# A change to a kernel

A Trainium2 kernel in Tile for eight cores. Each change is traced through the code before it is run; then its result is given, and at the end why.

## The inputs

From the reference program:

~~~python
kernel_name = 'mk_conv_seq_d2_conv_nchw256_12f591'
~~~

The reference program's inputs, by name, type and shape, before any split over the cores:

~~~text
x: bfloat16 [32, 256, 56, 56]
L0_conv_u: bfloat16 [256, 256]
L0_conv_clampVal: bfloat16 [256]
L1_conv_w_conv1: bfloat16 [256, 256]
L1_conv_g1: bfloat16 [256]
L1_conv_b1: bfloat16 [256]
L1_conv_w_dr: bfloat16 [128, 256]
L1_conv_b_dr: bfloat16 [128]
L1_conv_g_dr: bfloat16 [128]
L1_conv_be_dr: bfloat16 [128]
L1_conv_g_row: bfloat16 [128]
L1_conv_be_row: bfloat16 [128]
L1_conv_w_row: bfloat16 [128, 4, 128]
L1_conv_b_row: bfloat16 [512]
L1_conv_w_fc: bfloat16 [256, 512]
L1_conv_b_fc: bfloat16 [256]
~~~

## The kernel

This version passes the check below.

~~~python
from concourse import bass, mybir
from concourse.libnrt import PhysicalAddress, get_dma_mask_from_physical, logical_to_physical_core_id
from concourse.masks import make_identity
AF = mybir.ActivationFunctionType
OP = mybir.AluOpType
AX = mybir.AxisListType
F32 = mybir.dt.float32
BF = mybir.dt.bfloat16
F16 = mybir.dt.float16
NB = 4
HW = 3136
CH = 448
NTOK = 32 * HW
BN = 1.0 / (1.0 + 1e-5) ** 0.5
GROUPS = [(0, 2), (2, 2), (4, 2), (6, 1)]
SEG = HW // 8
TT = 98
STAGES = [(0, s, 2) for s in range(0, 8, 2)] + [(b, s, 4) for b in range(1, NB) for s in (0, 4)]
O1S = 1.0 / 16
DS = 1.0 / 128
SMIN = 2.0 ** -7
ACT_X = [(2, 1)]
DVE_RUNS = [(0, 0, 0), (0, 1, 1), (1, 0, 1), (1, 1, 1), (3, 0, 1)]
P1_ORDER = (
    "R000 R010 M000 R001 R011 M010 E000 M011 E010 R002 R012 M001 E011 M012 E001 D010 M002 E012 M013 E002 "
    "R10- D000 S000 A010 E013 M003 S010 R11- E003 D011 A000 S001 T1010 M100 T2010 D001 A011 M101 E100 "
    "T1000 M110 E101 T1011 M111 A001 D100 R20- E110 M102 T2001 E111 M112 T1001 U0 R21- M103 E102 D110 "
    "S111 E112 S011 M113 E103 U1 S200 A100 E113 U2 R30- M200 D101 A110 T1100 M201 E200 D111 M210 T2100 "
    "A101 E201 M211 T1110 U3 A111 D200 M213 T2110 E210 S110 E211 T1101 M202 E213 T1111 D210 M212 A200 "
    "R31- E202 M203 S101 T1200 E203 U4 M302 E212 D201 T2200 A210 M300 E302 D211 M301 A201 T1210 E300 M310 "
    "U5 T2210 E301 M311 A211 D300 T1201 M303 E310 S201 T2201 E311 S100 T1211 A300 D310 M312 T2211 E303 "
    "M313 E312 T1300 S300 E313 D301 S310 A310 T2300 S301 T1310 D311 A301 S311 Z0 T2310 D312 Z1 A311 T1301 "
    "P A312 T1311 T2311 T1312 T2312 "
)
def input_shard_spec():
    return {"x": (None, None, ("core_a", "core_b", "hbm"), None)}
def kernel(tc, ins, outs):
    nc = tc.nc
    out = outs[0]
    xv = ins["x"].rearrange("(b s) (h p) r c -> b h p s (r c)", s=8, p=128)
    ov = out.rearrange("(b s) (h p) (k r) c -> b k p h s (r c)", s=8, p=128, k=8)
    def col2(v):
        return v.rearrange("(h p) -> p h", p=128)
    with (
        tc.sbuf_pool(name="const", bufs=1) as cp,
        tc.sbuf_pool(name="big", bufs=1) as bp,
        tc.sbuf_pool(name="xp", bufs=4) as xp,
    ):
        mine1 = cp.tile([128, 7], F32, name="mine1")
        ev1 = cp.tile([128, 8, 7], F32, name="ev1")
        mine2 = cp.tile([128, 2], F32, name="mine2")
        ev2 = cp.tile([128, 8, 2], F32, name="ev2")
        p_sb = bp.tile([128, 2, NB, HW], F32, name="p_sb")
        q_sb = bp.tile([128, 2, NB, HW], F16, name="q_sb")
        land = p_sb[:].rearrange("p a b c -> p (a b c)").bitcast(BF).rearrange("p (s h c) -> p s h c", h=2, c=HW)
        qf = q_sb[:].rearrange("p a b c -> p (a b c)").bitcast(F32)
        junk = [qf[:, 0:896], qf[:, 896:1792]]
        yv = q_sb[:].bitcast(BF)
        u_sb = cp.tile([128, 2, 256], BF, name="u_sb")
        nc.scalar.dma_start(out=u_sb[:], in_=ins["L0_conv_u"].rearrange("(t p) o -> p t o", p=128))
        warm = cp.tile([128, 1], F32, name="warm")
        nc.vector.memset(warm[:], 0.0)
        nc.scalar.activation(out=warm[:], in_=warm[:], func=AF.Sigmoid)
        setup = tc.sbuf_pool(name="setup", bufs=1)
        sp = setup.__enter__()
        w1_sb = sp.tile([128, 2, 256], BF, name="w1_sb")
        wdr_sb = sp.tile([128, 256], BF, name="wdr_sb")
        wrow_sb = sp.tile([128, 4, 128], BF, name="wrow_sb")
        wfc_sb = sp.tile([128, 2, 128, 4], BF, name="wfc_sb")
        vecs = sp.tile([128, 16], BF, name="vecs")
        rows = sp.tile([128, 3, 128], BF, name="rows")
        g1b = sp.tile([128, 256], BF, name="g1b")
        idb = cp.tile([128, 128], BF, name="idb")
        idh = cp.tile([128, 128], F16, name="idh")
        make_identity(nc, idb[:])
        nc.gpsimd.tensor_copy(out=idh[:], in_=idb[:])
        idf = sp.tile([128, 128], F32, name="idf")
        def split3(dst, src, tmp):
            nc.vector.tensor_copy(out=dst[:, :, 0], in_=src)
            nc.vector.tensor_tensor(out=tmp, in0=src, in1=dst[:, :, 0], op=OP.subtract)
            nc.vector.tensor_copy(out=dst[:, :, 1], in_=tmp)
            nc.vector.tensor_tensor(out=dst[:, :, 2], in0=tmp, in1=dst[:, :, 1], op=OP.subtract)
        def load_rows(q):
            for i, key in enumerate(("L1_conv_b_dr", "L1_conv_g_dr", "L1_conv_be_dr")):
                q.dma_start(out=rows[:, i, :], in_=ins[key][:].unsqueeze(0).to_broadcast([128, 128]))
            q.dma_start(out=g1b[:], in_=ins["L1_conv_g1"][:].unsqueeze(0).to_broadcast([128, 256]))
        def load_weights(q):
            with nc.allow_non_contiguous_dma("small vectors"):
                for key, c0, n in (("L0_conv_clampVal", 0, 2), ("L1_conv_g1", 2, 2), ("L1_conv_b1", 4, 2),
                                   ("L1_conv_g_dr", 6, 1), ("L1_conv_g_row", 7, 1), ("L1_conv_be_row", 8, 1),
                                   ("L1_conv_b_fc", 9, 2), ("L1_conv_b_row", 11, 4)):
                    v = ins[key]
                    q.dma_start(out=vecs[:, c0:c0 + n], in_=col2(v) if n == 2 else v.rearrange("(p j) -> p j", p=128))
            q.dma_start(out=w1_sb[:], in_=ins["L1_conv_w_conv1"].rearrange("(t p) o -> p t o", p=128))
            q.dma_start(out=wdr_sb[:], in_=ins["L1_conv_w_dr"][:, :])
            q.dma_start(out=wrow_sb[:], in_=ins["L1_conv_w_row"][:, :, :])
            q.dma_start(out=wfc_sb[:], in_=ins["L1_conv_w_fc"].rearrange("(t p) (c j) -> p t c j", p=128, j=4))
        pay = [cp.tile([128, 5, n], F32, name=f"pay{k}") for k, (_, _, n) in enumerate(STAGES)]
        evg = [cp.tile([128, 8, 5, n], F32, name=f"evg{k}") for k, (_, _, n) in enumerate(STAGES)]
        with tc.collective(replica_groups=[list(range(8))], shared_outs=[ev1[:], ev2[:], p_sb[:]] + [e[:] for e in evg],
                           sems=32 + len(STAGES)) as cc:
            s_ag1, s_ag2 = cc.sems[:2]
            s_cr = cc.sems[2:4]
            s_arr = [cc.sems[4 + 7 * i:11 + 7 * i] for i in range(4)]
            s_g = cc.sems[32:]
            in_order = {mybir.EngineType.PE, mybir.EngineType.Activation, mybir.EngineType.DVE, mybir.EngineType.Pool}
            ms = tc.manual_schedule(engines=in_order)
            ms.__enter__()
            ssum = cp.tile([128, 2, 8], F32, name="ssum")
            mx = cp.tile([128, 2, 2, 16], F32, name="mx")
            nc.vector.memset(mx[:], -3.0e38)
            nc.vector.memset(ssum[:], 0.0)
            pone_cm = tc.psum_pool(name="pone", bufs=1)
            pone = pone_cm.__enter__()
            ps1_cm = tc.psum_pool(name="ps1", bufs=3)
            ps1 = ps1_cm.__enter__()
            racc = [pone.tile([128, 512], F32, name=f"qacc{m}") for m in range(2)]
            xt = {}
            XH = [(0, 1176), (1176, 1960), (1960, HW)]
            xq = q_sb[:].rearrange("p a b c -> p (a b c)").bitcast(BF).rearrange("p (s c) -> p s c", c=HW)
            for i, (b, h) in enumerate((b, h) for b in range(NB) for h in range(2)):
                xt[b, h] = xp.tile([128, HW], BF, name="xt")[:] if i < 4 else xq[:, i]
                if i >= 2:
                    nc.sync.dma_start(out=xt[b, h].rearrange("p (s c) -> p s c", c=SEG), in_=xv[b, h])
                if i == 1:
                    for c1, c2 in XH:
                        for k in range(2):
                            nc.sync.dma_start(out=xt[0, k][:, c1:c2].rearrange("p (s c) -> p s c", c=SEG), in_=xv[0, k][:, c1 // SEG:c2 // SEG])
            load_rows(nc.sync)
            load_weights(nc.sync)
            def relu_x(b, h, part):
                c1, c2 = (0, HW) if part is None else XH[part]
                v = xt[b, h][:, c1:c2]
                if (b, h) in ACT_X:
                    i = [t for t in ACT_X if t[1] == h].index((b, h))
                    i = 1 + 3 * i + (part or 0)
                    nc.scalar.activation(out=v, in_=v, func=AF.Relu, accum_out=ssum[:, h, i:i + 1])
                else:
                    nc.vector.tensor_scalar(out=v, in0=v, scalar1=0.0, scalar2=None, op0=OP.max)
            def keep_warm(pool, name, n):
                ps = pool.tile([128, 512], F32, name=name)
                for _ in range(n):
                    nc.tensor.matmul(ps[:], idb[:], u_sb[:].rearrange("p a b -> p (a b)"), start=True, stop=True)
            nd = [0]
            slots = {}
            def slot(kind, m):
                i = slots.get((kind, m), 0)
                slots[(kind, m)] = i + 1
                return mx[:, kind, m, i:i + 1]
            ps_of, d_of = {}, {}
            def mms(b, m, gi):
                c0, n = GROUPS[gi]
                ps = ps_of[b, m, gi] = ps1.tile([128, 2, 512], F32, name="ps")
                for j in range(n):
                    for k in range(2):
                        nc.tensor.matmul(
                            ps[:, j, :CH], u_sb[:, k, m * 128:(m + 1) * 128],
                            xt[b, k][:, (c0 + j) * CH:(c0 + j + 1) * CH],
                            start=(k == 0), stop=(k == 1))
            def evac(b, m, gi):
                c0, n = GROUPS[gi]
                ps = ps_of.pop((b, m, gi))
                dst = p_sb[:, m, b, c0 * CH:(c0 + n) * CH].rearrange("p (j c) -> p j c", c=CH)
                if (b, m, gi // 2) in DVE_RUNS:
                    nc.vector.tensor_scalar(out=dst, in0=ps[:, :n, :CH], scalar1=0.0, scalar2=None, op0=OP.add, op1=OP.max,
                                            accum_out=slot(0, m))
                else:
                    nc.scalar.copy(out=dst, in_=ps[:, :n, :CH])
            def run_of(b, m, ri):
                r0, w = ([(0, 896), (1792, 448), (2688, 224)] if (b, m) == (NB - 1, 1) else [(0, 896), (1792, 672)])[ri]
                return r0, w, p_sb[:, m, b, r0:r0 + w], p_sb[:, m, b, r0 + w:r0 + 2 * w]
            def diff(b, m, ri):
                r0, w, pa, pb_ = run_of(b, m, ri)
                d = d_of[b, m, ri] = qf[:, 896 * (2 + nd[0] % 5):][:, 0:w]
                nd[0] += 1
                nc.gpsimd.tensor_tensor(out=d, in0=pb_, in1=pa, op=OP.subtract)
            def relu_d(b, m, ri):
                d = d_of[b, m, ri]
                nc.scalar.activation(out=d, in_=d, func=AF.Relu)
            def run_min(b, m, ri):
                r0, w, pa, pb_ = run_of(b, m, ri)
                nc.vector.tensor_tensor_reduce(out=junk[0][:, 0:w], in0=d_of[b, m, ri], in1=pb_, scale=1.0, scalar=-3.0e38,
                                               op0=OP.subtract, op1=OP.max, accum_out=slot(1, m))
            def run_max(b, m, ri):
                r0, w, pa, pb_ = run_of(b, m, ri)
                nc.vector.tensor_tensor_reduce(out=junk[1][:, 0:w], in0=pa, in1=d_of[b, m, ri], scale=1.0, scalar=-3.0e38,
                                               op0=OP.add, op1=OP.max, accum_out=slot(0, m))
            pe_x = {h: [(b, h) for b in range(NB) if (b, h) not in ACT_X] for h in range(2)}
            sums = {h: [t for t in P1_ORDER.split() if t[0] == "S" and t[2] == str(h)] for h in range(2)}
            def sum_x(b, h, part):
                tok = f"S{b}{h}{part}"
                js = range(4) if part == 0 else range(4, 7)
                for j in js:
                    nc.tensor.matmul(racc[h][:, :CH], idb[:], xt[b, h][:, j * CH:(j + 1) * CH],
                                     start=(tok == sums[h][0] and j == js[0]), stop=(tok == sums[h][-1] and j == js[-1]))
            srow_ = sp.tile([128, 128], F32, name="srow_")
            s1b = sp.tile([128, 256], F32, name="s1b")
            bd = cp.tile([128, 128], F32, name="bd")
            vf = cp.tile([128, 16], F32, name="vf")
            b1c = vf[:, 4:6]
            berow = vf[:, 8:9]
            brow = vf[:, 11:15]
            cv4 = cp.tile([128, 2, 2], F32, name="cv4")
            ncv4 = cp.tile([128, 2, 2], F32, name="ncv4")
            c1024 = cp.tile([128, 2], F32, name="c1024")
            def small(i):
                if i == 0:
                    nc.gpsimd.tensor_scalar(out=srow_[:], in0=rows[:, 1], scalar1=BN, scalar2=None, op0=OP.mult)
                elif i == 1:
                    nc.gpsimd.tensor_scalar(out=s1b[:], in0=g1b[:], scalar1=BN * O1S, scalar2=None, op0=OP.mult)
                elif i == 2:
                    nc.gpsimd.tensor_tensor(out=bd[:], in0=rows[:, 0], in1=srow_[:], op=OP.mult)
                elif i == 3:
                    nc.gpsimd.tensor_tensor(out=bd[:], in0=bd[:], in1=rows[:, 2], op=OP.add)
                elif i == 4:
                    nc.gpsimd.tensor_scalar(out=bd[:], in0=bd[:], scalar1=-DS, scalar2=None, op0=OP.mult)
                else:
                    nc.gpsimd.tensor_copy(out=vf[:, 0:15], in_=vecs[:, 0:15])
                    for j in range(2):
                        nc.gpsimd.tensor_copy(out=cv4[:, j], in_=vecs[:, 0:2])
                    nc.gpsimd.tensor_scalar(out=ncv4[:], in0=cv4[:], scalar1=-1.0, scalar2=None, op0=OP.mult)
                    nc.gpsimd.memset(c1024[:], 1024.0)
                    nc.gpsimd.tensor_copy(out=idf[:], in_=idb[:])
            qj = cp.tile([128, CH], BF, name="qj")
            def sum_out(h):
                nc.scalar.activation(out=qj[:], in_=racc[h][:, :CH], func=AF.Identity, accum_out=ssum[:, h, 0:1])
            tmp2 = cp.tile([128, 2], F32, name="tmp2")
            mloc = cp.tile([128, 2], F32, name="mloc")
            mp = mine1[:, 4:7].bitcast(BF).rearrange("p (h i) -> p h i", i=3)
            def mean_parts():
                nc.gpsimd.tensor_tensor(out=ssum[:, :, 4:8], in0=ssum[:, :, 4:8], in1=ssum[:, :, 0:4], op=OP.add)
                nc.gpsimd.tensor_tensor(out=ssum[:, :, 6:8], in0=ssum[:, :, 6:8], in1=ssum[:, :, 4:6], op=OP.add)
                nc.gpsimd.tensor_tensor(out=mloc[:], in0=ssum[:, :, 6], in1=ssum[:, :, 7], op=OP.add)
                nc.gpsimd.tensor_scalar(out=mloc[:], in0=mloc[:], scalar1=1.0 / NTOK, scalar2=None, op0=OP.mult)
                nc.gpsimd.tensor_copy(out=mp[:, :, 0], in_=mloc[:])
                nc.gpsimd.tensor_tensor(out=tmp2[:], in0=mloc[:], in1=mp[:, :, 0], op=OP.subtract)
                nc.gpsimd.tensor_copy(out=mp[:, :, 1], in_=tmp2[:])
                nc.gpsimd.tensor_tensor(out=mp[:, :, 2], in0=tmp2[:], in1=mp[:, :, 1], op=OP.subtract)
            wz = p_sb[:, 1, NB - 1, 0:256].bitcast(BF)
            nc.vector.memset(wz, 0.0)
            ps = ps1.tile([128, 2, 512], F32, name="ps")
            for _ in range(7):
                nc.tensor.matmul(ps[:, 0, :], wz[:, 0:128], wz, start=True, stop=True)
            steps = {"R": relu_x, "M": mms, "E": evac, "D": diff, "A": relu_d, "T1": run_min, "T2": run_max, "S": sum_x,
                     "U": small, "Z": sum_out, "P": mean_parts}
            for tok in P1_ORDER.split():
                kind = tok[:2] if tok[0] == "T" else tok[0]
                steps[kind](*[None if c == "-" else int(c) for c in tok[len(kind):]])
            S_row = sp.tile([128, 128], F32, name="S_row")
            S_inv = sp.tile([128, 128], F32, name="S_inv")
            nc.vector.tensor_reduce(out=mine1[:, 0:4], in_=mx[:].rearrange("p a b c -> p (a b) c"), axis=AX.X, op=OP.max)
            inc1 = cc.remote_dma_broadcast_einops(ev1[:], mine1[:], remote_sem=s_ag1, repeat="R p f -> S p R f")
            nc.vector.scalar_tensor_tensor(out=S_row[:], in0=srow_[:], scalar=-1.0, in1=srow_[:], op0=OP.mult, op1=OP.max)
            nc.vector.tensor_scalar(out=S_row[:], in0=S_row[:], scalar1=SMIN, scalar2=None, op0=OP.max)
            nc.vector.reciprocal(out=S_inv[:], in_=S_row[:])
            ps1_cm.__exit__(None, None, None)
            psml_cm = tc.psum_pool(name="psml", bufs=2)
            psml = psml_cm.__enter__()
            pbig_cm = tc.psum_pool(name="pbig", bufs=4)
            pbig = pbig_cm.__enter__()
            uT = sp.tile([128, 2, 256], BF, name="uT")
            for ct in range(2):
                pt = psml.tile([128, 256], BF, name="psm")
                for ot in range(2):
                    nc.tensor.transpose(pt[:, ot * 128:(ot + 1) * 128], u_sb[:, ot, ct * 128:(ct + 1) * 128], idb[:])
                nc.scalar.copy(out=uT[:, ct], in_=pt[:])
            w1T = sp.tile([128, 2, 256], BF, name="w1T")
            for ot in range(2):
                pt = psml.tile([128, 256], BF, name="psm")
                for t in range(2):
                    nc.tensor.transpose(pt[:, t * 128:(t + 1) * 128], w1_sb[:, t, ot * 128:(ot + 1) * 128], idb[:])
                nc.scalar.copy(out=w1T[:, ot], in_=pt[:])
            A0 = sp.tile([128, 2, 256], F32, name="A0")
            for ct in range(2):
                pt = psml.tile([128, 256], F32, name="psm")
                for ot in range(2):
                    nc.tensor.matmul(pt[:], u_sb[:, ot, ct * 128:(ct + 1) * 128], w1T[:, ot], start=(ot == 0), stop=(ot == 1))
                nc.scalar.copy(out=A0[:, ct], in_=pt[:])
            wdT = sp.tile([128, 2, 128], BF, name="wdT")
            pt = psml.tile([128, 256], BF, name="psm")
            for t in range(2):
                nc.tensor.transpose(pt[:, t * 128:(t + 1) * 128], wdr_sb[:, t * 128:(t + 1) * 128], idb[:])
            nc.scalar.copy(out=wdT[:].rearrange("p t j -> p (t j)"), in_=pt[:])
            wfT = cp.tile([128, 4, 256], BF, name="wfT")
            def fc_weights(js):
                for j in js:
                    pt = psml.tile([128, 256], BF, name="psm")
                    for t in range(2):
                        nc.tensor.transpose(pt[:, t * 128:(t + 1) * 128], wfc_sb[:, t, :, j], idb[:])
                    nc.scalar.copy(out=wfT[:, j], in_=pt[:])
            s1c = cp.tile([128, 2], F32, name="s1c")
            nc.gpsimd.tensor_scalar(out=s1c[:], in0=vf[:, 2:4], scalar1=BN * O1S, scalar2=None, op0=OP.mult)
            nc.gpsimd.tensor_scalar(out=b1c, in0=b1c, scalar1=O1S, scalar2=None, op0=OP.mult)
            gm = sp.tile([128, 2], F32, name="gm")
            nc.gpsimd.tensor_scalar(out=gm[:, 0:1], in0=vf[:, 6:7], scalar1=BN, scalar2=None, op0=OP.mult)
            nc.vector.scalar_tensor_tensor(out=gm[:, 0:1], in0=gm[:, 0:1], scalar=-1.0, in1=gm[:, 0:1], op0=OP.mult, op1=OP.max)
            nc.vector.tensor_scalar(out=gm[:, 0:1], in0=gm[:, 0:1], scalar1=SMIN, scalar2=None, op0=OP.max)
            nc.vector.scalar_tensor_tensor(out=gm[:, 1:2], in0=vf[:, 7:8], scalar=BN / (HW * DS * DS), in1=gm[:, 0:1], op0=OP.mult, op1=OP.mult)
            sg = sp.tile([128, 128], F32, name="sg")
            wdrT = cp.tile([128, 2, 128], F16, name="wdrT")
            dTs = [cp.tile([TT, 4, 132], F16, name=f"dT{i}") for i in range(3)]
            wrp = cp.tile([128, 4, 128], F32, name="wrp")
            zb = cp.tile([128, 2], F32, name="zb")
            for dT in dTs:
                nc.gpsimd.memset(dT[:, :, 128:129], 1.0)
            fc_weights(range(4))
            rsum = sp.tile([128, 4], F32, name="rsum")
            for j in range(4):
                nc.scalar.activation(out=qj[:, 0:128], in_=wrow_sb[:, j], func=AF.Identity, accum_out=rsum[:, j:j + 1])
            keep_warm(psml, "psm", 4)
            cc.wait_inc(s_ag1, inc1, acquire=[ev1[:]])
            parts = ev1[:, :, 4:7].bitcast(BF).rearrange("p r (h i) -> p r h i", i=3)
            off = psml.tile([128, 2, 32], F32, name="psm")
            for m in range(2):
                for k in range(2):
                    nc.tensor.matmul(off[:, m, 0:24].rearrange("p (r i) -> p r i", i=3), u_sb[:, k, m * 128:(m + 1) * 128],
                                     parts[:, :, k, :], start=(k == 0), stop=(k == 1))
            keep_warm(psml, "psm", 8)
            gM = cp.tile([128, 4], F32, name="gM")
            nc.vector.tensor_reduce(out=gM[:], in_=ev1[:].rearrange("p r f -> p f r")[:, 0:4], axis=AX.X, op=OP.max)
            offs = cp.tile([128, 2], F32, name="offs")
            nc.vector.tensor_reduce(out=offs[:], in_=off[:, :, 0:24], axis=AX.X, op=OP.add)
            dm = cp.tile([128, 2, 2], F32, name="dm")
            nc.vector.tensor_tensor(out=dm[:, 0], in0=gM[:, 0:2], in1=offs[:], op=OP.subtract)
            nc.vector.tensor_tensor(out=dm[:, 1], in0=gM[:, 2:4], in1=offs[:], op=OP.add)
            nc.vector.tensor_tensor(out=dm[:], in0=dm[:], in1=cv4[:], op=OP.min)
            nc.vector.tensor_tensor(out=dm[:], in0=dm[:], in1=ncv4[:], op=OP.max)
            rng = cp.tile([128, 2], F32, name="rng")
            nc.vector.tensor_tensor(out=rng[:], in0=dm[:, 0], in1=dm[:, 1], op=OP.add)
            nc.vector.scalar_tensor_tensor(out=rng[:], in0=rng[:], scalar=0.0, in1=rng[:], op0=OP.is_equal, op1=OP.add)
            inv = cp.tile([128, 2], F32, name="inv")
            scl = cp.tile([128, 2], F32, name="scl")
            nc.vector.tensor_scalar(out=inv[:], in0=rng[:], scalar1=1.0 / 255.0, scalar2=None, op0=OP.mult)
            nc.vector.reciprocal(out=scl[:], in_=inv[:])
            qb = cp.tile([128, 2], F32, name="qb")
            nc.vector.tensor_tensor(out=qb[:], in0=dm[:, 1], in1=offs[:], op=OP.subtract)
            nc.vector.tensor_tensor(out=qb[:], in0=qb[:], in1=scl[:], op=OP.mult)
            nc.vector.tensor_tensor(out=qb[:], in0=qb[:], in1=c1024[:], op=OP.add)
            rb = sp.tile([128, 4], F32, name="rb")
            rbt = sp.tile([128, 4], F32, name="rbt")
            rbs = sp.tile([128, 4, 3], BF, name="rbs")
            def logit_constants():
                nc.gpsimd.tensor_scalar(out=rb[:], in0=rsum[:], scalar1=berow, scalar2=None, op0=OP.mult)
                nc.gpsimd.tensor_tensor(out=rb[:], in0=rb[:], in1=brow, op=OP.add)
                nc.gpsimd.tensor_copy(out=rbs[:, :, 0], in_=rb[:])
                nc.gpsimd.tensor_tensor(out=rbt[:], in0=rb[:], in1=rbs[:, :, 0], op=OP.subtract)
                nc.gpsimd.tensor_copy(out=rbs[:, :, 1], in_=rbt[:])
                nc.gpsimd.tensor_tensor(out=rbs[:, :, 2], in0=rbt[:], in1=rbs[:, :, 1], op=OP.subtract)
            qacc = [pone.tile([128, 512], F32, name=f"qacc{m}") for m in range(2)]
            mq3 = cp.tile([128, 1], F32, name="mq3")
            qj2 = xp.tile([128, HW], BF, name="xt")[:]
            def clip(v):
                nc.vector.tensor_scalar(out=v, in0=v, scalar1=1024.0, scalar2=1279.0, op0=OP.max, op1=OP.min)
            def clip_sum(b, m):
                dst = q_sb[:, m, b]
                if (b, m) == (0, 0):
                    clip(dst[:, 5 * CH:])
                    clip(dst[:, 0:3 * CH])
                    clip(dst[:, 3 * CH:5 * CH])
                    order = (5, 6, 0, 1, 2, 3, 4)
                else:
                    clip(dst)
                    order = range(7)
                if (b, m) != ACT_Q:
                    for i, j in enumerate(order):
                        nc.tensor.matmul(qacc[m][:, :CH], idh[:], dst[:, j * CH:(j + 1) * CH],
                                         start=(b == 0 and i == 0), stop=(b == NB - 1 and i == 6))
            ACT_Q = (2, 0)
            last = None
            for b in range(NB):
                for m in range(2):
                    s_, b_ = scl[:, m:m + 1], qb[:, m:m + 1]
                    src, dst = p_sb[:, m, b], q_sb[:, m, b]
                    c1, c2 = (3 * CH, 5 * CH) if b == 0 and m == 0 else (1120, 2464)
                    nc.scalar.activation(out=dst[:, 0:c1], in_=src[:, 0:c1], func=AF.Identity, scale=s_, bias=b_)
                    nc.gpsimd.tensor_scalar(out=dst[:, c1:c2], in0=src[:, c1:c2], scalar1=s_, scalar2=b_, op0=OP.mult, op1=OP.add)
                    nc.vector.tensor_scalar(out=dst[:, c2:], in0=src[:, c2:], scalar1=s_, scalar2=b_, op0=OP.mult, op1=OP.add)
                    if last:
                        clip_sum(*last)
                    last = (b, m)
            clip_sum(*last)
            nc.scalar.activation(out=qj2, in_=q_sb[:, ACT_Q[1], ACT_Q[0]], func=AF.Identity, accum_out=mq3[:])
            nc.gpsimd.tensor_tensor(out=bd[:], in0=bd[:], in1=S_inv[:], op=OP.mult)
            nc.gpsimd.tensor_tensor(out=sg[:], in0=srow_[:], in1=S_inv[:], op=OP.mult)
            nc.gpsimd.tensor_scalar(out=sg[:], in0=sg[:], scalar1=DS / O1S, scalar2=None, op0=OP.mult)
            nc.gpsimd.tensor_tensor(out=wdrT[:], in0=wdT[:], in1=sg[:].unsqueeze(1).to_broadcast([128, 2, 128]), op=OP.mult)
            us = cp.tile([128, 2, 256], BF, name="us")
            Af = A0
            Ag = cp.tile([128, 2, 256], F16, name="Ag")
            for ct in range(2):
                nc.vector.scalar_tensor_tensor(out=Af[:, ct], in0=A0[:, ct], scalar=inv[:, ct:ct + 1], in1=s1b[:], op0=OP.mult, op1=OP.mult)
            nc.vector.tensor_copy(out=Ag[:], in_=Af[:])
            for ct in range(2):
                nc.vector.tensor_scalar(out=us[:, ct], in0=uT[:, ct], scalar1=inv[:, ct:ct + 1], scalar2=None, op0=OP.mult)
            mq = cp.tile([128, 2], F32, name="mq")
            nc.scalar.activation(out=qj[:], in_=qacc[0][:, :CH], func=AF.Identity, accum_out=mq[:, 0:1])
            nc.vector.tensor_reduce(out=mq[:, 1:2], in_=qacc[1][:, :CH], axis=AX.X, op=OP.add)
            nc.vector.tensor_tensor(out=mq[:, 0:1], in0=mq[:, 0:1], in1=mq3[:], op=OP.add)
            m2 = mine2[:].bitcast(F16).rearrange("p (h i) -> p h i", i=2)
            nc.vector.tensor_scalar(out=m2[:, :, 0], in0=mq[:], scalar1=1.0 / NTOK, scalar2=None, op0=OP.mult)
            nc.vector.scalar_tensor_tensor(out=m2[:, :, 1], in0=mq[:], scalar=1.0 / NTOK, in1=m2[:, :, 0], op0=OP.mult, op1=OP.subtract)
            inc2 = cc.remote_dma_broadcast_einops(ev2[:], mine2[:], remote_sem=s_ag2, repeat="R p f -> S p R f")
            nc.gpsimd.tensor_scalar(out=wrp[:], in0=wrow_sb[:], scalar1=gm[:, 1:2], scalar2=None, op0=OP.mult)
            nc.gpsimd.tensor_tensor(out=wrp[:], in0=wrp[:], in1=S_row[:].unsqueeze(1).to_broadcast([128, 4, 128]), op=OP.mult)
            logit_constants()
            pw = psml.tile([128, 2, 32], F32, name="psm")
            for t in range(2):
                for k in range(2):
                    nc.tensor.matmul(pw[:, t, 0:24].rearrange("p (r i) -> p r i", i=3), w1T[:, k, t * 128:(t + 1) * 128],
                                     parts[:, :, k, :], start=(k == 0), stop=(k == 1))
            mnv = cp.tile([128, 2], F32, name="mnv")
            nc.vector.tensor_reduce(out=mnv[:], in_=parts.rearrange("p r h i -> p h r i"), axis=AX.XY, op=OP.add)
            ob0 = cp.tile([128, 2], F32, name="ob0")
            nc.vector.tensor_reduce(out=ob0[:], in_=pw[:, :, 0:24], axis=AX.X, op=OP.add)
            nc.vector.tensor_tensor(out=ob0[:], in0=ob0[:], in1=s1c[:], op=OP.mult)
            nc.vector.tensor_tensor(out=ob0[:], in0=ob0[:], in1=b1c, op=OP.add)
            ob = cp.tile([128, 2], F32, name="ob")
            yb = cp.tile([128, 2], F32, name="yb")
            pbs = cp.tile([128, 4], F32, name="pbs")
            def conv1_chunk(b, t, seg):
                ps = pbig.tile([128, 512], F32, name="ps")
                for k in range(2):
                    nc.tensor.matmul(ps[:, :SEG], Ag[:, k, t * 128:(t + 1) * 128], q_sb[:, k, b, seg * SEG:(seg + 1) * SEG],
                                     start=(k == 0), stop=(k == 1))
                return ps
            def y_chunk(b, t, seg):
                ps = pbig.tile([128, 512], F32, name="ps")
                for k in range(2):
                    nc.tensor.matmul(ps[:, :SEG], us[:, k, t * 128:(t + 1) * 128], q_sb[:, k, b, seg * SEG:(seg + 1) * SEG],
                                     start=(k == 0), stop=(k == 1))
                return ps
            early = {(i, t): conv1_chunk(0, t, i) for i in range(2) for t in range(2)}
            keep_warm(psml, "psm", 4)
            cc.wait_inc(s_ag2, inc2, acquire=[ev2[:]])
            parts2 = ev2[:].bitcast(F16).rearrange("p r (h i) -> p r h i", i=2)
            pb = psml.tile([128, 4, 32], F32, name="psm")
            for i, wt in enumerate((Ag, us)):
                for t in range(2):
                    for k in range(2):
                        nc.tensor.matmul(pb[:, 2 * i + t, 0:16].rearrange("p (r i) -> p r i", i=2), wt[:, k, t * 128:(t + 1) * 128],
                                         parts2[:, :, k, :], start=(k == 0), stop=(k == 1))
            nc.vector.tensor_reduce(out=pbs[:], in_=pb[:, :, 0:16], axis=AX.X, op=OP.add)
            nc.vector.tensor_tensor(out=ob[:], in0=ob0[:], in1=pbs[:, 0:2], op=OP.subtract)
            wk_cm = tc.sbuf_pool(name="wk", bufs=2)
            wk = wk_cm.__enter__()
            prod = wfc_sb[:, 0].rearrange("p c j -> p (c j)").rearrange("p (j c) -> p j c", j=4)
            wrT = cp.tile([128, 4, 128], F32, name="wrT")
            o1s, ninc, atts = {}, {}, {}
            nseg = [0]
            def front(k):
                b, s0, n = STAGES[k]
                if b not in o1s:
                    o1s[b] = [xp.tile([128, HW], BF, name="xt")[:].bitcast(F16) for _ in range(2)]
                for seg in range(s0, s0 + n):
                    for t in range(2):
                        ps = early[seg, t] if k == 0 else conv1_chunk(b, t, seg)
                        dst = o1s[b][t][:, seg * SEG:(seg + 1) * SEG]
                        if k > 0 or t == 0:
                            nc.scalar.activation(out=dst, in_=ps[:, :SEG], func=AF.Relu, bias=ob[:, t:t + 1])
                        else:
                            nc.vector.tensor_scalar(out=dst, in0=ps[:, :SEG], scalar1=ob[:, t:t + 1], scalar2=0.0, op0=OP.add, op1=OP.max)
            def cov(k, i, dT):
                G = pone.tile([128, 512], F32, name=f"qacc{nseg[0] % 2}")
                nseg[0] += 1
                for a in range(4):
                    nc.tensor.matmul(G[:, 0:129], dT[:, a, 0:128], dT[:, a, 0:129], start=(a == 0), stop=(a == 3))
                nc.scalar.copy(out=pay[k][:, 4, i:i + 1], in_=G[:, 128:129])
                for j in range(4):
                    nc.vector.tensor_tensor_reduce(out=prod[:, j], in0=wrp[:, j], in1=G[:, 0:128], scale=1.0, scalar=0.0, op0=OP.mult,
                                                   op1=OP.add, accum_out=pay[k][:, j, i:i + 1])
            def mid(k):
                b, s0, n = STAGES[k]
                last = None
                for i, seg in enumerate(range(s0, s0 + n)):
                    pd = psml.tile([TT, 4, 128], F32, name="psm")
                    for a in range(4):
                        t0 = seg * SEG + a * TT
                        for h in range(2):
                            nc.tensor.matmul(pd[:, a], o1s[b][h][:, t0:t0 + TT], wdrT[:, h], start=(h == 0), stop=(h == 1))
                    dT = dTs[(b * 8 + seg) % 3]
                    nc.vector.tensor_tensor(out=dT[:, :, 0:128], in0=pd[:], in1=bd[0:TT].unsqueeze(1).to_broadcast([TT, 4, 128]), op=OP.max)
                    if last:
                        cov(k, *last)
                    last = (i, dT)
                    yield
                cov(k, *last)
                yield
            def exchange(k):
                if k < len(STAGES):
                    ninc[k] = cc.remote_dma_broadcast_einops(evg[k][:], pay[k][:], remote_sem=s_g[k], repeat="R p j s -> S p R j s")
            def logits(k):
                b, s0, n = STAGES[k]
                if k == 0:
                    keep_warm(psml, "psm", 4)
                cc.wait_inc(s_g[k], ninc[k], acquire=[evg[k][:]])
                sums = wk.tile([128, 5, 4], F32, name="sums")[:, :, :n]
                nc.vector.tensor_reduce(out=sums, in_=evg[k][:].rearrange("p r j s -> p j s r"), axis=AX.X, op=OP.add)
                t4 = psml.tile([128, 4, 4], F32, name="psm")[:, :, :n]
                for j in range(4):
                    nc.tensor.matmul(t4[:, j], wrT[:, j], sums[:, 4], start=True, stop=True)
                yield
                r4 = wk.tile([128, 4, 4], F32, name="r4")[:, :, :n]
                nc.vector.tensor_tensor(out=r4, in0=t4, in1=sums[:, 4:5].to_broadcast([128, 4, n]), op=OP.mult)
                nc.vector.tensor_tensor(out=r4, in0=r4, in1=sums[:, 0:4], op=OP.add)
                if k == 0:
                    keep_warm(psml, "psm", 3)
                rr = wk.tile([128, 2, 4, 4], BF, name="rr")[:, :, :, :n]
                nc.vector.tensor_copy(out=rr[:, 0], in_=r4)
                nc.vector.tensor_tensor(out=rr[:, 1], in0=r4, in1=rr[:, 0], op=OP.subtract)
                z = psml.tile([128, 2, 4], F32, name="psm")[:, :, :n]
                att = wk.tile([128, 2, 4], F32, name="att")[:, :, :n]
                attb = wk.tile([128, 2, 4], F32, name="attb")[:, :, :n]
                for t in range(2):
                    for i in range(2):
                        for j in range(4):
                            nc.tensor.matmul(z[:, t], wfT[:, j, t * 128:(t + 1) * 128], rr[:, i, j],
                                             start=(i == 0 and j == 0), stop=(i == 1 and j == 3))
                yield
                for t in range(2):
                    nc.scalar.activation(out=att[:, t], in_=z[:, t], func=AF.Sigmoid, bias=zb[:, t:t + 1])
                nc.vector.tensor_tensor(out=attb, in0=att, in1=yb[:].unsqueeze(2).to_broadcast([128, 2, n]), op=OP.mult)
                atts[k] = att, attb
                yield
            def scaled(k):
                b, s0, n = STAGES[k]
                att, attb = atts[k]
                for i, seg in enumerate(range(s0, s0 + n)):
                    pss = [y_chunk(b, t, seg) for t in range(2)]
                    for t in range(2):
                        dst = yv[:, t, b, seg * SEG:(seg + 1) * SEG]
                        src = pss[t][:, :SEG]
                        if t == 0:
                            nc.scalar.activation(out=dst, in_=src, func=AF.Identity, scale=att[:, t, i:i + 1], bias=attb[:, t, i:i + 1])
                        else:
                            nc.vector.tensor_scalar(out=dst, in0=src, scalar1=yb[:, t:t + 1], scalar2=att[:, t, i:i + 1], op0=OP.add, op1=OP.mult)
            def ship(k):
                b, s0, n = STAGES[k]
                side = s0 // 4
                pieces = [(s0, n, s_arr[side + 2 if n == 2 and s0 % 4 == 0 else side])]
                for arm in tc.SwitchCoreId([mybir.EngineType.Pool, mybir.EngineType.SP], n=256):
                    me = arm.logical % 8
                    base = (arm.logical - me) % 128
                    par = arm.node_id_4 & 1
                    def phys(r):
                        return logical_to_physical_core_id(base + r, par, trn_type="TRN2")
                    def engines(r):
                        return bin(get_dma_mask_from_physical(phys(r), phys(0))).count("1")
                    def store(r, src, p0, np_):
                        for h in range(2):
                            nc.sync.dma_start(out=ov[b, r, :, h, p0:p0 + np_],
                                              in_=src[:, h, p0 * SEG:(p0 + np_) * SEG].rearrange("p (s c) -> p s c", c=SEG))
                    if me == 0:
                        exchange(k + 1)
                        if k == 0:
                            cc.wait_entry_barrier(synchronizes=[ev1[:]])
                            for seg in range(n):
                                store(0, yv[:, :, b], seg, 1)
                        if b > 0:
                            for r in range(1, 8):
                                pa = PhysicalAddress.from_phys(phys(r))
                                mask = get_dma_mask_from_physical(phys(0), phys(r))
                                eng = [e for e in range(16) if mask >> e & 1][r % 8]
                                cc.remote_sem_update(s_cr[side], pid=pa.pnc, routing_id=pa.rid, dma_engine_mask=1 << eng,
                                                     release=[land[:, r - 1, :, side * 4 * SEG:(side + 1) * 4 * SEG]])
                        for p0, np_, sem in pieces:
                            for r in range(1, 8):
                                cc.wait_inc(sem[r - 1], 2 * engines(r), acquire=[land[:, r - 1, :, p0 * SEG:(p0 + np_) * SEG]])
                                store(r, land[:, r - 1], p0, np_)
                            if k > 0:
                                store(0, yv[:, :, b], p0, np_)
                    else:
                        pa = PhysicalAddress.from_phys(phys(0))
                        if b > 0:
                            exchange(k + 1)
                            cc.wait_inc(s_cr[side], 1, block_collective=True)
                        for p0, np_, sem in pieces:
                            c1, c2 = p0 * SEG, (p0 + np_) * SEG
                            for h in range(2):
                                cc.remote_dma(land[:, me - 1, h, c1:c2], yv[:, h, b, c1:c2], remote_sem=sem[me - 1], pid=pa.pnc,
                                              routing_id=pa.rid, dma_engine_mask=get_dma_mask_from_physical(phys(me), phys(0)))
                        if b == 0:
                            exchange(k + 1)
            front(0)
            for _ in mid(0):
                pass
            exchange(0)
            pt = psml.tile([128, 4, 128], F32, name="psm")
            for j in range(4):
                nc.tensor.transpose(pt[:, j], wrp[:, j], idf[:])
            nc.scalar.activation(out=wrT[:], in_=pt[:], func=AF.Copy, scale=-1.0 / HW)
            pz = psml.tile([128, 2, 4], F32, name="psm")
            for t in range(2):
                for j in range(4):
                    nc.tensor.matmul(pz[:, t, 0:3], wfT[:, j, t * 128:(t + 1) * 128], rbs[:, j, :], start=(j == 0), stop=(j == 3))
            nc.vector.tensor_reduce(out=zb[:], in_=pz[:, :, 0:3], axis=AX.X, op=OP.add)
            nc.vector.tensor_tensor(out=zb[:], in0=zb[:], in1=vf[:, 9:11], op=OP.add)
            nc.vector.tensor_tensor(out=yb[:], in0=mnv[:], in1=pbs[:, 2:4], op=OP.subtract)
            for k in range(len(STAGES)):
                ahead = iter(())
                if k + 1 < len(STAGES):
                    front(k + 1)
                    ahead = mid(k + 1)
                if k > 0:
                    next(ahead, None)
                    next(ahead, None)
                for _ in logits(k):
                    if k > 0:
                        next(ahead, None)
                if k > 1:
                    for _ in ahead:
                        pass
                scaled(k)
                for _ in ahead:
                    pass
                ms.__exit__(None, None, None)
                ship(k)
                ms = tc.manual_schedule(engines=in_order)
                ms.__enter__()
            ms.__exit__(None, None, None)
            wk_cm.__exit__(None, None, None)
            setup.__exit__(None, None, None)
            pbig_cm.__exit__(None, None, None)
            psml_cm.__exit__(None, None, None)
            pone_cm.__exit__(None, None, None)
~~~

## The check

Each version is built for the chip and then run in the instruction-level simulator with its race detector on. The run must end, and the outputs must be finite and agree with the reference within bounds. A version can fail by a data race, a semaphore race, a deadlock, NaN or inf, wrong values, a read of memory that it has not written, or a refusal by the build. The simulator fills memory that was never written with NaN and refuses most reads of bytes that still belong to an earlier tile. Tile gives a tile its slot at its first write; tiles of one tag take their slots in the order in which the code first writes them, while other ready work may be reordered; a deadlock over slots is found when the kernel is built.

## Change 1, to the kernel above

~~~diff
--- before.py
+++ after.py
@@ -95,8 +95,8 @@
             q.dma_start(out=wdr_sb[:], in_=ins["L1_conv_w_dr"][:, :])
             q.dma_start(out=wrow_sb[:], in_=ins["L1_conv_w_row"][:, :, :])
             q.dma_start(out=wfc_sb[:], in_=ins["L1_conv_w_fc"].rearrange("(t p) (c j) -> p t c j", p=128, j=4))
-        pay = [cp.tile([128, 5, n], F32, name=f"pay{k}") for k, (_, _, n) in enumerate(STAGES)]
-        evg = [cp.tile([128, 8, 5, n], F32, name=f"evg{k}") for k, (_, _, n) in enumerate(STAGES)]
+        pay = [cp.tile([128, 9, n], F32, name=f"pay{k}") for k, (_, _, n) in enumerate(STAGES)]
+        evg = [cp.tile([128, 8, 9, n], F32, name=f"evg{k}") for k, (_, _, n) in enumerate(STAGES)]
         with tc.collective(replica_groups=[list(range(8))], shared_outs=[ev1[:], ev2[:], p_sb[:]] + [e[:] for e in evg],
                            sems=32 + len(STAGES)) as cc:
             s_ag1, s_ag2 = cc.sems[:2]
@@ -464,7 +464,7 @@
                 nseg[0] += 1
                 for a in range(4):
                     nc.tensor.matmul(G[:, 0:129], dT[:, a, 0:128], dT[:, a, 0:129], start=(a == 0), stop=(a == 3))
-                nc.scalar.copy(out=pay[k][:, 4, i:i + 1], in_=G[:, 128:129])
+                nc.scalar.copy(out=pay[k][:, 8, i:i + 1], in_=G[:, 128:129])
                 for j in range(4):
                     nc.vector.tensor_tensor_reduce(out=prod[:, j], in0=wrp[:, j], in1=G[:, 0:128], scale=1.0, scalar=0.0, op0=OP.mult,
                                                    op1=OP.add, accum_out=pay[k][:, j, i:i + 1])
@@ -484,6 +484,10 @@
                     last = (i, dT)
                     yield
                 cov(k, *last)
+                t4 = psml.tile([128, 4, 4], F32, name="psm")[:, :, :n]
+                for j in range(4):
+                    nc.tensor.matmul(t4[:, j], wrT[:, j], pay[k][:, 8], start=True, stop=True)
+                nc.scalar.copy(out=pay[k][:, 4:8], in_=t4)
                 yield
             def exchange(k):
                 if k < len(STAGES):
@@ -493,23 +497,20 @@
                 if k == 0:
                     keep_warm(psml, "psm", 4)
                 cc.wait_inc(s_g[k], ninc[k], acquire=[evg[k][:]])
-                sums = wk.tile([128, 5, 4], F32, name="sums")[:, :, :n]
+                sums = wk.tile([128, 9, 4], F32, name="sums")[:, :, :n]
                 nc.vector.tensor_reduce(out=sums, in_=evg[k][:].rearrange("p r j s -> p j s r"), axis=AX.X, op=OP.add)
-                t4 = psml.tile([128, 4, 4], F32, name="psm")[:, :, :n]
-                for j in range(4):
-                    nc.tensor.matmul(t4[:, j], wrT[:, j], sums[:, 4], start=True, stop=True)
-                yield
                 r4 = wk.tile([128, 4, 4], F32, name="r4")[:, :, :n]
-                nc.vector.tensor_tensor(out=r4, in0=t4, in1=sums[:, 4:5].to_broadcast([128, 4, n]), op=OP.mult)
+                nc.vector.tensor_tensor(out=r4, in0=sums[:, 4:8], in1=sums[:, 8:9].to_broadcast([128, 4, n]), op=OP.mult)
                 nc.vector.tensor_tensor(out=r4, in0=r4, in1=sums[:, 0:4], op=OP.add)
-                if k == 0:
-                    keep_warm(psml, "psm", 3)
                 rr = wk.tile([128, 2, 4, 4], BF, name="rr")[:, :, :, :n]
                 nc.vector.tensor_copy(out=rr[:, 0], in_=r4)
                 nc.vector.tensor_tensor(out=rr[:, 1], in0=r4, in1=rr[:, 0], op=OP.subtract)
-                z = psml.tile([128, 2, 4], F32, name="psm")[:, :, :n]
+                zt = psml.tile([128, 512], F32, name="psm")
+                z = zt[:, 0:8].rearrange("p (t s) -> p t s", t=2)[:, :, :n]
                 att = wk.tile([128, 2, 4], F32, name="att")[:, :, :n]
-                attb = wk.tile([128, 2, 4], F32, name="attb")[:, :, :n]
+                attb = wk.tile([128, 4], F32, name="attb")[:, :n]
+                for _ in range(4 if k < 4 else 0):
+                    nc.tensor.matmul(zt[:, 8:512], idb[:], u_sb[:].rearrange("p a b -> p (a b)")[:, 0:504], start=True, stop=True)
                 for t in range(2):
                     for i in range(2):
                         for j in range(4):
@@ -518,7 +519,7 @@
                 yield
                 for t in range(2):
                     nc.scalar.activation(out=att[:, t], in_=z[:, t], func=AF.Sigmoid, bias=zb[:, t:t + 1])
-                nc.vector.tensor_tensor(out=attb, in0=att, in1=yb[:].unsqueeze(2).to_broadcast([128, 2, n]), op=OP.mult)
+                nc.scalar.activation(out=attb, in_=att[:, 0], func=AF.Copy, scale=yb[:, 0:1])
                 atts[k] = att, attb
                 yield
             def scaled(k):
@@ -530,7 +531,7 @@
                         dst = yv[:, t, b, seg * SEG:(seg + 1) * SEG]
                         src = pss[t][:, :SEG]
                         if t == 0:
-                            nc.scalar.activation(out=dst, in_=src, func=AF.Identity, scale=att[:, t, i:i + 1], bias=attb[:, t, i:i + 1])
+                            nc.scalar.activation(out=dst, in_=src, func=AF.Identity, scale=att[:, t, i:i + 1], bias=attb[:, i:i + 1])
                         else:
                             nc.vector.tensor_scalar(out=dst, in0=src, scalar1=yb[:, t:t + 1], scalar2=att[:, t, i:i + 1], op0=OP.add, op1=OP.mult)
             def ship(k):
@@ -581,13 +582,15 @@
                         if b == 0:
                             exchange(k + 1)
             front(0)
-            for _ in mid(0):
-                pass
-            exchange(0)
+            ahead = mid(0)
+            next(ahead)
+            next(ahead)
             pt = psml.tile([128, 4, 128], F32, name="psm")
             for j in range(4):
                 nc.tensor.transpose(pt[:, j], wrp[:, j], idf[:])
             nc.scalar.activation(out=wrT[:], in_=pt[:], func=AF.Copy, scale=-1.0 / HW)
+            next(ahead)
+            exchange(0)
             pz = psml.tile([128, 2, 4], F32, name="psm")
             for t in range(2):
                 for j in range(4):
~~~

### Trace

1. The diff in order.
 - `pay` goes from 5 to 9 rows, `evg` likewise (const pool, bufs=1).
 - `cov` writes row 8 instead of row 4.
 - `mid` gains a `psm` tile `t4`, four matmuls reading `wrT` and `pay[k][:, 8]`, and a ScalarE copy into rows 4:8.
 - `logits` loses its `t4` and one yield. `sums` grows to 9 rows; `z` becomes a view of the bank-wide `zt`, with warm matmuls on columns 8:512; the separate `keep_warm` of 3 goes.
 - `attb` becomes [128, 4], written by ScalarE; `scaled` indexes it so.
 - The prologue steps `mid(0)` by hand around the making of `wrT`.

2. Is moving the product before the reduction still right? Before: `wrT[:, j]` times the sum over cores of row 4. Now each core sends `wrT[:, j]` times its own row, and `tensor_reduce` adds eight of them. `wrT` comes from weights and `S_row`, identical on every core, so linearity gives the same value up to fp32 rounding. `sums[:, 8:9]` is the former `sums[:, 4:5]`. The values agree.

3. Who writes `wrT` before its first read? `mid(0)` has n=2. The first `next` does the seg 0 `pd`; the second does the seg 1 `pd` and `cov(0, 0)`. Then come the transposes and `nc.scalar.activation(out=wrT[:]...)`. The third `next` runs `cov` for i=1, the four matmuls and the copy. Columns 0 and 1 of row 8 are both written by then. `exchange(0)` follows, with rows 0:4, 4:8 and 8 filled. That order closes it.

4. Are later generators drained before their exchange? `logits` now yields twice. At k=1, `mid(2)` (n=2, three yields) gets 2+2 calls and ends. At k=3, `mid(4)` (n=4, five yields) gets four calls, and `if k > 1` drains it. At k=0, the loop after `scaled(0)` drains `mid(1)`. At k=9 `ahead` is empty and `exchange(10)` is skipped. `exchange(k + 1)` in `ship(k)` therefore always follows a complete payload.

5. PSUM: `pone` 2 banks, `psml` 2, `pbig` 4, eight in all. Can the `psm` order lock? At k=3: `pd0`, `pd1`, `zt`, `pd2`, Sigmoid reads `z`, `pd3`, `t4`. `pd2` needs `pd1` released, and its DVE reader is already issued. `pd3` needs `zt` or `pd2` released; both Sigmoids come earlier on ScalarE, and `pd2`'s DVE max comes earlier too. `t4` needs `pd2` released by its DVE max. At the prologue, `pt` needs `pd0` released, already read. No cycle.

6. `zt`: 2 KiB is one bank. The warm output is 504 fp32 columns from column 8, ending at 512. The later `z` matmuls start their own groups; t=1's start clears only bits, and t=0 is finished by then, as the Trainium skill's PSUM page states. Sigmoid reads columns 0:n and 4:4+n only, all written. The warm columns are never read.

7. `attb`: `activation(... AF.Copy, scale=yb[:, 0:1])` uses a [128,1] fp32 pointer, which the ScalarE page allows as a scale. `yb` is computed before the loop. Only t=0 uses `attb`, so one row suffices. `r4` now reads two SBUF inputs on DVE, both starting at partition 0, legal.

8. Space. Growth of `evg`: 4 × 256 + 6 × 512 = 4096 B, so the total matters; tiles are padded to 32 B. The big pool: `p_sb` 100352, `q_sb` 50176; `xp` 4 × 6272 = 25088. Sum 175616.

9. Setup pool: w1 1024, wdr 512, wrow 1024, wfc 2048, vecs 32, rows 768, g1b 512, idf 512, srow_ 512, s1b 1024, S_row 512, S_inv 512, uT 1024, w1T 1024, A0 2048, wdT 512, sg 512, and five small ones at 32. Sum 14272. It stays open until after `wk` closes.

10. Const pool without `pay` and `evg`: mine/ev 352, u_sb 1024, warm 32, idb and idh 512 give 1920. ssum to mloc (64, 256, 512, 64, 32, 32, 32, 896, 32, 32) give 1952. wfT 2048, s1c 32, wdrT 512, dT 3168, wrp 2048, zb 32 give 7840. gM to mq3 give 256. us, Ag 2048 and six small ones 192 give 2240. wrT 2048. Sum 16256.

11. Before: `pay` 4 × 64 + 6 × 96 = 832, `evg` 4 × 320 + 6 × 640 = 5120, `wk` 2 × (96+64+64+32+32) = 576. Total 175616 + 14272 + 16256 + 6528 = 212672. After: `pay` 4 × 96 + 6 × 160 = 1344, `evg` 4 × 576 + 6 × 1152 = 9216, `wk` 2 × 352 = 704. Total 217408.

12. The Trainium skill's SBUF page gives 224 KiB less 16 KiB of descriptor scratch, about 208 KiB usable: 212992 B. The old kernel fits with 320 B left, in keeping with its aliasing (`prod` in `wfc_sb`, `Af = A0`, `junk` in `q_sb`). The new one exceeds it by 4416 B. Dropping all padding would recover under 1 KiB, which does not close the gap. No other tile shrinks below its padded size: `attb` stays at 32 B.

13. Weighing: data flow, ordering, slots and PSUM all hold. The one fault is the SBUF total, certain on every schedule if the usable size is 212992 B; the page's "about" leaves some doubt, since a smaller carveout would let it fit. Forecast: the build refuses the kernel for lack of space when the pools are laid out, before anything runs.

Verdict before the run: the build refuses it (chance of passing: 35 in 100).

### Result

The version was refused by the build.

~~~text
ValueError: Not enough space for pool "setup" with 13.9375 kb per partition, max_allocated=0 in MemoryType.SB. There was 10.15625 kb per partition left
Pool allocated at kernel.py:79
~~~

## Trying a fix

Step 12 found this. Pool "setup" needs 13.9375 kb, the 14272 B of step 9, and 10.15625 kb, 10400 B, is left. The gap is 3872 B, plus 704 B for `wk`: 4576 B must go. `land[:, 7]`, which is `p_sb[:, 1, NB - 1]`, is idle after quantization.

~~~diff
--- before.py
+++ after.py
@@ -300,5 +300,6 @@
             wdrT = cp.tile([128, 2, 128], F16, name="wdrT")
             dTs = [cp.tile([TT, 4, 132], F16, name=f"dT{i}") for i in range(3)]
-            wrp = cp.tile([128, 4, 128], F32, name="wrp")
+            idle = p_sb[:, 1, NB - 1]
+            wrp = idle[:, 0:512].rearrange("p (j c) -> p j c", j=4)
             zb = cp.tile([128, 2], F32, name="zb")
             for dT in dTs:
@@ -385,5 +386,5 @@
             nc.gpsimd.tensor_scalar(out=sg[:], in0=sg[:], scalar1=DS / O1S, scalar2=None, op0=OP.mult)
             nc.gpsimd.tensor_tensor(out=wdrT[:], in0=wdT[:], in1=sg[:].unsqueeze(1).to_broadcast([128, 2, 128]), op=OP.mult)
-            us = cp.tile([128, 2, 256], BF, name="us")
+            us = idle[:, 1024:1280].bitcast(BF).rearrange("p (t o) -> p t o", t=2)
             Af = A0
             Ag = cp.tile([128, 2, 256], F16, name="Ag")
@@ -445,5 +446,5 @@
             wk = wk_cm.__enter__()
             prod = wfc_sb[:, 0].rearrange("p c j -> p (c j)").rearrange("p (j c) -> p j c", j=4)
-            wrT = cp.tile([128, 4, 128], F32, name="wrT")
+            wrT = idle[:, 512:1024].rearrange("p (j c) -> p j c", j=4)
             o1s, ninc, atts = {}, {}, {}
             nseg = [0]
~~~

Moving `wrp`, `wrT` and `us` frees 5120 B, so `setup` and `wk` fit with 544 B left. All three are first written after the last `p_sb` reads in program order, and peers land only in `land[:, 0]` to `land[:, 6]`. The risks are a dependency tracker that treats `p_sb` more coarsely than its views, and a fault in the new order of `mid` and `logits`. Both look smaller than the gain. Chance of passing: 80 in 100.

The patched version passed the check.

The pass confirms that space was the only fault the check finds in this version, and that `mid` and `logits` run cleanly in their new order; the patched version was not run on a chip. The patch cures the fault and keeps the whole change. It gives up placement freedom: `wrp`, `wrT` and `us` must now wait for the uses of `p_sb[:, 1, NB - 1]` before them. The three moves were not tested apart, and `Ag` could move likewise.

## Why change 1 failed

The deciding rule is the build's own: all pools open at once must fit in a partition, and `setup` stays open until after `wk` closes.

All but 128 B of the growth, which `wk` adds, is in `const`, opened before `setup`. In padded bytes `evg` takes 9216 where it took 5120, and `pay` 1344 where it took 832, 4608 B more in all. Before the change `setup` and `wk` fitted with 160 B to spare, and that spare was all that protected them.

On a chip. The build refuses this version, so no program exists and nothing reaches a chip.

The trace in hindsight. The forecast was right, and steps 8 to 12 decided it.

Step 12's figures are 160 B off. "fits with 320 B left": before the change, 10400 + 4608 − 14272 − 576 leaves 160. "exceeds it by 4416 B": the build's figures give 4576. Which 160 B step 12 lacks, a lower limit or unlisted bytes, the message does not show; the limit that step 12 used was itself approximate.

The refusal settles step 13's doubt that "a smaller carveout would let it fit". Steps 2 to 7 on data flow and slots were not run in this version; the patched version keeps those lines and passed.

To carry over. When a change widens tiles that exist once per stage, add the pools in padded bytes: here ten `evg` and ten `pay` tiles grew by 4608 B where about 160 B were spare.
